# A change to a kernel

A Trainium2 kernel in raw Bass. Each change is traced through the code before it is run; then its result is given, and at the end why.

## The inputs

The reference program's inputs, by name, type and shape:

~~~text
x: float32 [128, 64, 128]
ctx_1024: float32 [128, 64, 128]
L0_ffn_gate_w: float32 [8, 128]
L0_ffn_w1: float32 [8, 128, 128]
L0_ffn_b1: float32 [8, 128]
L0_ffn_w2: float32 [8, 128, 128]
L0_ffn_b2: float32 [8, 128]
L0_ffn_w3: float32 [8, 128, 128]
L0_ffn_b3: float32 [8, 128]
L0_ffn_sw1: float32 [256, 128]
L0_ffn_sw2: float32 [256, 128]
L0_ffn_sw3: float32 [128, 256]
L1_xattn_Wq: float32 [128, 128]
L1_xattn_bq: float32 [128]
L1_xattn_qk_b: float32 [128]
L1_xattn_Wv: float32 [128, 128]
L1_xattn_bv: float32 [128]
L1_ffn_clip_x: float32 [1]
L1_ffn_clip_down: float32 [1]
L1_ffn_w_gate: float32 [352, 128]
L1_ffn_w_up: float32 [352, 128]
L1_ffn_w_down: float32 [128, 352]
~~~

## The kernel

This version passes the check below. Parts that the changes do not touch are left out, as marked.

~~~python
from contextlib import ExitStack
import concourse.bass as bass
from concourse import mybir
fp32 = mybir.dt.float32
fp32r = mybir.dt.float32r
bf16 = mybir.dt.bfloat16
i32 = mybir.dt.int32
ALU = mybir.AluOpType
ACT = mybir.ActivationFunctionType
AX = mybir.AxisListType
RMAX = bass.bass_isa.ReduceOp.max
P = 128
TOK = 8192
SEQ = 64
CH = 512
# ... lines 16 to 21 stand in the diff
EPS = 1e-5
QMAX = 127.0
MAGIC = 12582912.0
SPLIT = (0, 1, 2, 3, 4, 5, 6, 7)
WHOLE = tuple(e for e in range(E) if e not in SPLIT)
W1, W3, SW1, SW2, W2 = 0, 8, 16, 18, 20
NW = W2 + len(SPLIT)
# ... lines 29 to 31 left out
def build(nc, x, ctxT, wall, wfull, biases, b3rep, b3pick, gateT, wqT, wvT, wgu, wd, clips, ident, causal, down8, out):
# ... lines 33 to 36 left out
    with ExitStack() as ctx:
# ... lines 38 to 43 left out
        X = sb("X", [P, TOK])
        arena = sb("arena", [P, 3 * TOK])
        ctx_t = arena[:, 0:TOK]
        n2_t = arena[:, TOK:2 * TOK]
        misc = arena[:, 2 * TOK:3 * TOK]
        ctx_now, sm, xn, n2, n2_now = (misc[:, i * 1024:(i + 1) * 1024].rearrange("p (b n) -> p b n", b=2) for i in range(5))
        wstage = misc[:, 5120:5120 + W2 * P].rearrange("p (b n) -> p b n", n=P)
        cm = misc[:, 7680:7808]
        ones = misc[:, 7808:7936]
        wb = misc[:, 0:4096].rearrange("p (h t n) -> p h t n", h=2, t=TPC)
        m3 = misc[:, 4096:6144].rearrange("p (b n) -> p b n", b=4)
        prod = misc[:, 6144:8192].rearrange("p (b n) -> p b n", b=4)
        n3, n3_t, q_t, v_t, v_tok, pr_t, pr_flat = (
# ... lines 57 to 64 stand in the diff
        nl = sb("nl", [P, CH], fp32r)
        xh = sb("xh", [P, 4, CH], fp32r)
        xl = sb("xl", [P, 4, CH], fp32r)
# ... lines 68 to 72 left out
        w2stage = hid_b[:, 0:2, :].rearrange("p b n -> p (b n)")[:, 0:len(SPLIT) * P]\
            .rearrange("p (b n) -> p b n", n=P)
        gg = sb("gg", [P, 2, CH])
        work = sb("work", [P, 5 * CH])
        ga, zz, yy, yf = (work[:, i * CH:(i + 1) * CH] for i in range(4))
        wgu_f = work[:, 0:768].rearrange("p (b n) -> p b n", n=P)
        wd_f = work[:, 768:1152]
        wgu_q = work[:, 1152:1536].bitcast(bf16)
        wd_q = work[:, 1536:1728].bitcast(bf16)
        wd_diag = work[:, 1792:1920]
        b3a = work[0:24, 1920:2048]
# ... lines 84 to 89 stand in the diff
        g_mtr = work[:, 1536:1664].bitcast(bf16)
        g_mask = work[:, 2304:2432].bitcast(bf16)
        g_m = work[:, 2432:2464]
        g_r = work[:, 2464:2496]
# ... lines 94 to 103 left out
        b3s = sb("b3s", [P, E, P], bf16)
        pick = sb("pick", [24, 3 + E])
        bias = sb("bias", [P, 19])
        bqk = sb("bqk", [P, 1])
        gate_w = sb("gate_w", [P, E])
        wgq = sb("wgq", [P, 2 * NB_FFN * P], bf16)
        wdq = sb("wdq", [P, NB_FFN * P], bf16)
        wgu_s = sb("wgu_s", [P, 8])
        wgu_i = sb("wgu_i", [P, 8])
        down_scale = sb("down_scale", [P, P])
        id32 = sb("id32", [P, P])
        id16 = sb("id16", [P, P], bf16)
        d8 = sb("d8", [P, E])
        eps_t = sb("eps_t", [P, 1])
# ... lines 118 to 126 left out
        mv = [None, None] + [sb(f"mv{i}", [P, NT, 2]) for i in (2, 3)]
        sd = [None, None] + [sb(f"sd{i}", [P, NT]) for i in (2, 3)]
        rs = [None, None] + [sb(f"rs{i}", [P, NT]) for i in (2, 3)]
# ... lines 130 to 140 left out
        bank = [ctx.enter_context(nc.psum_tensor(f"bank{i}", [P, CH], fp32)) for i in range(8)]
# ... lines 142 to 145 left out
        wgu_pe = bank[7][:, :].bitcast(bf16)[:, 0:2 * NB_FFN * P]
        wd_pe = bank[3][:, :].bitcast(bf16)[:, 0:NB_FFN * P]
        down_pe = bank[3][:, 2 * P:3 * P]
# ... lines 149 to 157 left out
        LOADS = [(0, 1), (1, 1), (2, 2), (4, 4), (8, 8)]
        x_dma = [sem(f"x_dma{i}") for i in range(len(LOADS))]
        c_dma = [sem(f"c_dma{i}") for i in range(len(LOADS))]
# ... lines 161 to 174 left out
        S = {n: sem(n) for n in names}
# ... lines 176 to 184 left out
        def paired(engine, slot, lag, head=8, peeled=0):
# ... lines 186 to 190 left out
            for c in range(NCH - peeled, NCH + lag):
                slot(c, c % 2)
        def wait(engine, name, value):
            if not isinstance(value, int) or value > 0:
                engine.wait_ge(S[name], value)
# ... lines 196 to 216 stand in the diff
                for dram, tr, stored in ((weight_dram, g_tr, "weight_stored"), (mask_dram, g_mtr, "mask_stored")):
                    sp.dma_start(dram[rows, :].rearrange("(g p) k -> p g k", p=P), tr.rearrange("p (g k) -> p g k", k=P))\
                        .then_inc(S[stored], 16)
                sp.wait_ge(S["weight_stored"], 16 * (half + 1))
                sp.wait_ge(S["mask_stored"], 16 * (half + 1))
# ... lines 222 to 224 left out
            def broadcast(c, half):
                src = w_v[bass.ds(c, 1), :, half * 512:half * 512 + 512]
                src = src.rearrange("c t n -> (c t) n").partition_broadcast(P)
                sp.dma_start(wb[:, half, :, :], src).then_inc(S[f"wb_dma{half}"], 16)
            def masks(c):
                for part in range(3):
                    dst = mk[part * E:(part + 1) * E, bass.ds((c % 2) * CH, CH)].rearrange("e (t k) -> e t k", t=TPC)
                    src = k_v[bass.ds(c, 1), :, :, :].rearrange("c e t k -> (c e) t k")
                    sp.dma_start(dst, src).then_inc(S["mk_dma"], 16)
            sp.wait_ge(S["pool_consts"], 1)
            masks(0)
            sp.wait_ge(S["o_done"], NCH)
            broadcast(0, 0)
            sp.wait_ge(S["base_done"], NCH)
            sp.wait_ge(S["t2_done"], NCH)
            broadcast(0, 1)
            sp.wait_ge(S["mk_dma"], 48)
            masks(1)
            def hold(name, value):
                sp.wait_ge(S[name], value)
                sp.sem_inc(S["sp_held"], 1)
            def next_chunk(c):
                hold("xs_done", E * c - 4)
                broadcast(c, 0)
                hold("xs_done", E * c)
# ... lines 250 to 264 stand in the diff
                    .then_inc(S["out_dma"], 16)
            sp.wait_ge(S["out_dma"], 16 * NCH)
        @block.tensor
        def _(pe):
            mm = nc.tensor.matmul
# ... lines 270 to 283 stand in the diff
                    wait(pe, "sm_done", c - 1)
                    for t in range(TPC):
                        tile = ctx_now[:, p, t * P:(t + 1) * P]
                        last = mm(s_bank[p][:, t * P:(t + 1) * P], tile, tile, start=True, stop=True)
# ... lines 288 to 303 left out
                if has(c, 6):
                    wait(pe, "n2_copied", c - 5)
                    if isinstance(c, int) and c == 6:
                        wait(pe, "wprep_done", 1)
                    for t in range(TPC):
                        half = 1 if isinstance(c, int) and c - 6 >= NCH // 2 else 0
                        col = ((c - 6 - half * NCH // 2) * TPC + t) * E
# ... lines 311 to 316 stand in the diff
                pe.wait_ge(S["routed"], half + 1)
                for g in range(2):
                    cols = slice(g * P, (g + 1) * P)
                    nc.tensor.transpose(tr_bank[half][:, cols], g_a[:, cols], id32[:, :])
                    last = nc.tensor.transpose(mtr_bank[half][:, cols], g_mask[:, cols], id16[:, :])
# ... lines 322 to 330 left out
            def stage_b(c, e):
# ... lines 332 to 378 left out
                if e == 6 and has(c, 1):
                    wait(pe, "acc_done", E * c)
                    wait(pe, "g_done", 2 * c + 2 if here else 2 * NCH)
                    for t in range(TPC):
                        cols = slice(t * P, (t + 1) * P)
# ... lines 384 to 390 stand in the diff
            steps(pe, stage_b)
            def stage_c(c, p):
                if has(c):
# ... lines 394 to 400 left out
                    mm(bank[1][:, :], wv[:, :], ctx_t[:, bass.ts(c, CH)], start=True, stop=True).then_inc(S["vt_pe"], 1)
# ... lines 402 to 407 left out
                if has(c):
                    wait(pe, "n3t_done", c + 1)
                    wait(pe, "qt_done", c)
                    mm(bank[2][:, :], wq[:, :], n3_t[:, p, :], start=True, stop=True).then_inc(S["qt_pe"], 1)
# ... lines 412 to 418 left out
                if has(c, 2):
# ... lines 420 to 422 left out
                    for t in range(TPC):
                        cols = slice(t * P, (t + 1) * P)
                        last = mm(bank[6][:, cols], pr_t[:, p, cols], v_tok[:, p, cols], start=True, stop=True)
                    last.then_inc(S["o3_pe"], 1)
                if has(c):
                    wait(pe, "qt_done", c + 1)
                    wait(pe, "vt_done", c + 1)
                    wait(pe, "sub_done", c - 1)
                    for t in range(TPC):
                        for half in range(2):
                            cols = slice(t * P + half * SEQ, t * P + half * SEQ + SEQ)
                            last = mm(sc_bank[p][half * SEQ:(half + 1) * SEQ, t * SEQ:(t + 1) * SEQ], q_t[:, p, cols],
                                      v_t[:, p, cols], start=True, stop=True)
                    last.then_inc(S["sc_pe"], 1)
            pe.wait_ge(S["c_weights"], 32)
# ... lines 438 to 468 left out
        def _(act):
            A = nc.scalar.activation
# ... lines 471 to 475 left out
            def stage_a(c, p):
                if has(c, 1):
                    wait(act, "aggr1_done", c)
                    wait(act, "recip1", c - 2)
                    A(sd_a[:, 0, 1 - p, :], mv_a[:, 0, 1 - p, :, 1], ACT.Sqrt, bias=eps_t[:, :]).then_inc(S["sqrt1"], 1)
                if has(c):
                    wait(act, "landed", c + 1)
                    wait(act, "s_done", c - 1)
                    A(ctx_now[:, p, :], ctx_t[:, bass.ts(c, CH)], ACT.Copy).then_inc(S["ctx_copied"], 1)
                if has(c, 4):
                    wait(act, "aggr2_done", c - 3)
                    wait(act, "recip2", c - 5)
                    A(sd_a[:, 1, p, :], mv_a[:, 1, p, :, 1], ACT.Sqrt, bias=eps_t[:, :]).then_inc(S["sqrt2"], 1)
                if has(c, 6):
                    wait(act, "t2_done", c - 5)
                    wait(act, "logits_done", c - 7)
                    A(n2_now[:, p, :], t2_bank[p], ACT.Copy).then_inc(S["n2_copied"], 1)
                    A(n2_t[:, bass.ts(c - 6, CH)], t2_bank[p], ACT.Copy).then_inc(S["n2_stored"], 1)
                if has(c, 1):
                    wait(act, "nb1_done", c)
                    wait(act, "o_done", c - 2)
                    wait(act, "base_done", c - 2)
                    for t in range(TPC):
# ... lines 499 to 513 stand in the diff
                if isinstance(c, int) and c == 18:
                    copy_routes(0)
            def route_exp(half):
                act.wait_ge(S["shifted"], half + 1)
                A(g_sc, g_a, ACT.Exp).then_inc(S["exp_g"], 1)
            def copy_routes(half):
                act.wait_ge(S["route_t"], half + 1)
                A(g_tr, tr_bank[half], ACT.Copy)
                A(g_mtr, mtr_bank[half], ACT.Copy).then_inc(S["tr_copied"], 1)
            paired(act, stage_a, 6, peeled=2)
            route_exp(1)
            act.wait_ge(S["small_dma"], 112)
            A(sig[:, :], clip[:, :], ACT.Exp, scale=-1.0).then_inc(S["expclip"], 1)
            def stage_b(c, e):
# ... lines 528 to 531 left out
                if here and e in (3, 6):
# ... lines 533 to 535 left out
                    A(ga, bank[6][:, :], ACT.Silu).then_inc(S["ga_done"], 1)
                if e == 1 and has(c, 1):
                    wait(act, "z_done", c)
                    wait(act, "zz_added", c - 1)
                    A(zz, bank[6][:, :], ACT.Copy).then_inc(S["zz_done"], 1)
                k = (e - 3) % E
                if step_exists(c, e, 3):
                    wait(act, "p1_done", n - 2)
                    wait(act, "hl_done", n - 4)
                    A(hid_b[:, k % 2, :], p1_bank[k % 2], ACT.Silu, bias=bias[:, k:k + 1]).then_inc(S["silu_done"], 1)
                    if k in SPLIT:
                        wait(act, "p2_done", n - 6)
                        A(hh[:, k % 4, :], p1_bank[k % 2], ACT.Silu, bias=bias[:, k:k + 1]).then_inc(S["hh_done"], 1)
                if here:
                    wait(act, "xs_done", n + 1)
                    wait(act, "p3_done", n - 3)
                    A(xh[:, e % 4, :], xs[:, e % 2, :], ACT.Copy).then_inc(S["xh_done"], 1)
                if step_exists(c, e, 3):
# ... lines 554 to 568 stand in the diff
                if has(c):
                    wait(act, "t3_done", c + 1)
                    wait(act, "qt_pe", c - 1)
                    A(n3_t[:, p, :], bank[0][:, :], ACT.Copy).then_inc(S["n3t_done"], 1)
# ... lines 573 to 575 left out
                    A(v_t[:, p, :], bank[1][:, :], ACT.Identity, bias=bias[:, 18:19]).then_inc(S["vt_done"], 1)
                if has(c, 2):
                    wait(act, "pt_pe", c - 1)
                    wait(act, "o3_pe", c - 3)
                    A(pr_t[:, p, :], bank[4][:, :], ACT.Copy).then_inc(S["pt_done"], 1)
# ... lines 581 to 586 stand in the diff
                    for half in range(2):
                        rows = slice(half * SEQ, (half + 1) * SEQ)
                        A(pr[1 - p][rows, :, half * SEQ:(half + 1) * SEQ], sc[rows, 1 - p, :, :], ACT.Exp, scale=SCORE_SCALE)\
                            .then_inc(S["exp_done"], 1)
                if has(c, 1):
                    wait(act, "v_pe", c)
# ... lines 593 to 600 stand in the diff
                    for i, b in enumerate((2, 0, 1)):
                        wait(act, "gu_done", 3 * (c - 2) + i + 1)
                        if b == 2:
# ... lines 604 to 608 left out
                        if b == 2:
                            A(up_2, bank[6][:, :], ACT.Identity, scale=wgu_i[:, 5:6]).then_inc(S["up_done"], 1)
                if has(c, 1):
                    wait(act, "t4_done", c)
                    wait(act, "gu_done", 3 * (c - 2))
                    A(xq[:, 1 - p, :], t4_bank[1 - p], ACT.Copy).then_inc(S["xq_done"], 1)
            paired(act, stage_d1, 2, head=4)
            act.wait_ge(S["qs_dve"], 2)
            def stage_d2(c, p):
                if has(c, 2):
                    wait(act, "hmagic_done", c - 1)
                    wait(act, "down_done", c - 3)
                    A(hq[:, p, 2 * CH:3 * CH], arena[:, bass.ds(((c - 2) * 3 + 2) * CH, CH)], ACT.Identity,
                      bias=minus_magic_t[:, :]).then_inc(S["hq_act"], 1)
                if has(c):
                    wait(act, "hclamp_done", c + 1)
                    hid = arena[:, bass.ds(c * 3 * CH, 3 * CH)]
                    A(hid, hid, ACT.Identity, scale=qs[:, 1, 3:4], bias=magic_t[:, :]).then_inc(S["hmagic_done"], 1)
            paired(act, stage_d2, 2, head=4)
        @block.vector
# ... lines 629 to 651 stand in the diff
                last.then_inc(S[f"stat{norm + 1}_done"], 1)
            def stats_aggregate(norm, c):
                dve.wait_ge(S[f"stat{norm + 1}_done"], c + 1)
                dve.sem_inc(S["dve_held"], 1)
# ... lines 656 to 658 left out
            def stats_keep(norm, c):
                dve.wait_ge(S[f"aggr{norm + 1}_done"], c + 1)
                V.tensor_copy(mv[norm][:, bass.ds(c * TPC, TPC), :], mv_now[:, norm % 2, :, :]).then_inc(S[f"stats{norm + 1}"], 1)
# ... lines 662 to 664 left out
            def aggregate_a(norm, c, p, used):
# ... lines 666 to 668 left out
                dve.sem_inc(S["dve_held"], 1)
# ... lines 670 to 672 left out
            def stage_a(c, p):
# ... lines 674 to 682 left out
                if has(c, 1):
                    wait(dve, "recip1", c)
                    V.scalar_tensor_tensor(nb_a[:, 1 - p, :], mv_a[:, 0, 1 - p, :, 0], -1.0, rs_a[:, 0, 1 - p, :],
                                           ALU.mult, ALU.mult).then_inc(S["nb1_done"], 1)
                if has(c, 3):
# ... lines 688 to 690 left out
                    V.tensor_tensor(X[:, cols], X[:, cols], o_bank[1 - p], ALU.add).then_inc(S["x1_done"], 1)
                if has(c):
                    aggregate_a(0, c, p, ("sqrt1", "nb1_done"))
                if has(c, 1):
                    wait(dve, "s_done", c)
                    wait(dve, "o_done", c - 2)
                    V.tensor_tensor(tile4(sm[:, 1 - p, :]), tile4(s_bank[1 - p]), cm[:, :].rearrange("p (a n) -> p a n", a=1)
                                    .broadcast_to([P, TPC, P]), ALU.mult).then_inc(S["sm_done"], 1)
                if isinstance(c, int) and c in (15, 16, 17):
                    route(0, 2 * c - 29)
                if has(c, 4):
                    wait(dve, "sqrt2", c - 3)
                    wait(dve, "n2_done", c - 5)
                    V.reciprocal(rs_a[:, 1, p, :], sd_a[:, 1, p, :]).then_inc(S["recip2"], 1)
# ... lines 705 to 710 stand in the diff
            def link(instruction):
                count[0] += 1
                instruction.then_inc(S["route"], 1)
                dve.wait_ge(S["route"], count[0])
# ... lines 715 to 718 left out
            def route(half, part):
                first = d8[:, :].rearrange("p (a e) -> p a e", a=1).broadcast_to([P, HT, E])
                if part == 0:
                    dve.wait_ge(S["logits_done"], (half + 1) * NCH // 2)
                    dve.wait_ge(S["wprep_done"], 1)
                    dve.wait_ge(S["b3_ready"], 1)
# ... lines 725 to 728 left out
                    V.tensor_tensor(by_expert(g_a), logits, per_tile(g_m), ALU.subtract).then_inc(S["shifted"], 1)
# ... lines 730 to 734 left out
                if part in (2, 4):
                    src, hot = (g_sc, g_b) if part == 2 else (g_a, g_c)
# ... lines 737 to 739 left out
                if part in (3, 5):
                    hot = g_b if part == 3 else g_c
                    link(V.tensor_reduce(g_m, by_expert(hot), AX.X, ALU.max))
                    link(V.tensor_tensor(by_expert(hot), by_expert(hot), per_tile(g_m), ALU.is_equal))
                if part == 3:
                    link(V.scalar_tensor_tensor(g_a, g_b, -2.0, g_sc, ALU.mult, ALU.add))
                if part == 5:
                    link(V.tensor_tensor(g_b, g_b, g_c, ALU.add))
                if part == 6:
# ... lines 749 to 754 stand in the diff
                here = has(c)
                if here:
                    half = e // 4
# ... lines 758 to 760 left out
                    V.tensor_tensor(tile4(xs[:, e % 2, :]), tile4(n2_t[:, bass.ts(c, CH)]),
                                    wb[:, half, :, e % 4 * P:(e % 4 + 1) * P], ALU.mult).then_inc(S["xs_done"], 1)
# ... lines 763 to 768 left out
                if step_exists(c, e, 6):
# ... lines 770 to 773 left out
                    V.scalar_tensor_tensor(prod[:, k % 4, :], p2_bank[k % 2], bias[:, 8 + k:9 + k], m3[:, k % 4, :],
                                           ALU.add, ALU.mult).then_inc(S["prod_done"], 1)
                if here and e in (3, 6):
# ... lines 777 to 779 left out
                    V.tensor_tensor(gg[:, i, :], bank[7][:, :], ga, ALU.mult).then_inc(S["g_done"], 1)
                if e == 7 and chunk_follows(c):
                    wait(dve, "ab_done", 2 * (c + 1))
# ... lines 783 to 788 stand in the diff
                    link(V.reciprocal(sig[:, :], sig[:, :]))
                if e == 1 and has(c, 2):
                    wait(dve, "yt_done", c)
                    cols = bass.ts(c - 2, CH)
                    V.tensor_tensor(X[:, cols], X[:, cols], bank[7][:, :], ALU.add).then_inc(S["x2_done"], 1)
                if e == 2 and has(c, 2):
                    wait(dve, "x2_done", c)
                    stats_rows(2, c - 2)
# ... lines 797 to 811 stand in the diff
                    raw = sc_bank[1 - p].rearrange("p (t k) -> p t k", t=TPC)
                    V.tensor_reduce(mx[:, :], raw, AX.X, ALU.max).then_inc(S["max_done"], 1)
                x3 = X[:, bass.ts(c - 3, CH)] if has(c, 3) else None
                if has(c, 3):
                    wait(dve, "o3_pe", c - 2)
                    V.tensor_tensor(x3, x3, bank[6][:, :], ALU.add).then_inc(S["x3_done"], 1)
                if has(c, 1):
                    wait(dve, "max_done", c)
                    wait(dve, "exp_done", 2 * (c - 2))
                    V.tensor_tensor(sc[:, 1 - p, :, :], raw, mx[:, :].rearrange("p (t a) -> p t a", a=1)
                                    .broadcast_to([P, TPC, SEQ]), ALU.subtract).then_inc(S["sub_done"], 1)
# ... lines 823 to 829 left out
                if has(c, 1):
                    wait(dve, "exp_done", 2 * c)
                    wait(dve, "rinv_done", c - 1)
                    V.tensor_reduce(rsum[:, :], pr[1 - p], AX.X, ALU.add).then_inc(S["sum_done"], 1)
                if has(c, 3):
                    stats_keep(3, c - 3)
                if has(c, 1):
                    wait(dve, "sum_done", c)
# ... lines 838 to 844 stand in the diff
            dve.wait_ge(S["nb4_done"], 1)
            dve.wait_ge(S["row_mm_done"], NCH)
            steps_done = [0]
            def link_d(instruction):
                steps_done[0] += 1
                instruction.then_inc(S["qs_step"], 1)
# ... lines 851 to 859 left out
            V.tensor_reduce(qs[:, 0, 0:1], norm_mm[:, :, :].rearrange("p a t -> p (a t)"), AX.X, ALU.max,
                            apply_absolute_value=True).then_inc(S["qs_own"], 1)
# ... lines 862 to 866 left out
            def stage_d1(c, p):
# ... lines 868 to 872 left out
                if has(c, 3):
                    wait(dve, "h_done", 2 * (c - 2))
                    wait(dve, "h2_done", c - 2)
                    V.tensor_reduce(am[:, bass.ds(c - 3, 1)], arena[:, bass.ds((c - 3) * 3 * CH, 3 * CH)], AX.X, ALU.max,
                                    apply_absolute_value=True).then_inc(S["hmax_done"], 1)
# ... lines 878 to 896 left out
            def stage_d2(c, p):
# ... lines 898 to 900 left out
                if has(c, 2):
                    wait(dve, "hmagic_done", c - 1)
                    wait(dve, "down_done", c - 3)
                    V.tensor_scalar(hq[:, p, 0:2 * CH], arena[:, bass.ds((c - 2) * 3 * CH, 2 * CH)], MAGIC, None,
                                    ALU.subtract).then_inc(S["hq_dve"], 1)
                if has(c, 3):
                    wait(dve, "down_done", c - 2)
                    wait(dve, "added_done", c - 4)
                    V.tensor_tensor(tile4(scaled[:, 1 - p, :]), tile4(down_bank[1 - p]),
                                    down_scale[:, :].rearrange("p (a n) -> p a n", a=1).broadcast_to([P, TPC, P]),
                                    ALU.mult).then_inc(S["scaled_done"], 1)
            paired(dve, stage_d2, 3, head=6)
        @block.gpsimd
        def _(pool):
            G = nc.gpsimd
            G.memset(eps_t[:, :], EPS)
            G.memset(magic_t[:, :], MAGIC)
            G.memset(minus_magic_t[:, :], -MAGIC)
            G.memset(ones[:, :], 1.0)
            G.memset(mk[:, :], 0.0)
            G.memset(b3s[:, :, :], 0.0)
# ... lines 922 to 944 stand in the diff
                G.tensor_tensor(tile4(dst), tile4(X[:, bass.ts(c, CH)]), mean.broadcast_to([P, TPC, P]), ALU.subtract)\
                    .then_inc(S[centred], 1)
                pool.wait_ge(S[centred], c + 1)
                G.tensor_tensor(tile4(dst), tile4(dst), per_token(inverse), ALU.mult).then_inc(S[done], 1)
            def stage_a(c, p):
                if has(c):
# ... lines 951 to 965 stand in the diff
                    wait(pool, "silu_done", E * c + e + 1)
                    wait(pool, "hh_done", split_count(c, e))
                    wait(pool, "p2_done", E * c + e - 1)
                    G.tensor_tensor(hl[:, e % 2, :], hid_b[:, e % 2, :], hh[:, e % 4, :].bitcast(fp32),
                                    ALU.subtract).then_inc(S["hl_done"], 1)
                if step_exists(c, e, 4) and e != 4:
# ... lines 972 to 982 left out
                    G.tensor_tensor(yf if k == 7 else yy, prod[:, 0, :] if k == 1 else yy, prod[:, k % 4, :], ALU.add)\
                        .then_inc(S["acc_done"], 2 if k == 1 else 1)
                    if k == 4:
                        wait(pool, "acc_done", n + 1)
# ... lines 987 to 993 stand in the diff
            pool.wait_ge(S["recip3"], 1)
            def stage_c(c, p):
# ... lines 996 to 1001 stand in the diff
                    normalise(n3[:, p, :], mv[2][:, tiles, 0:1], rs[2][:, tiles], c, "centred2", "n3_done")
            paired(pool, stage_c, 3, head=4)
            pool.wait_ge(S["qs_own"], 1)
            G.partition_all_reduce(qs[:, 0, 1:2], qs[:, 0, 0:1], P, RMAX).then_inc(S["qs_all"], 1)
            pool.wait_ge(S["step_done"], 1)
            def stage_d1(c, p):
                if has(c):
                    tiles = bass.ts(c, TPC)
                    wait(pool, "norm_m_done", c - 1)
                    G.tensor_tensor(tile4(norm_q[:, p, :]), tile4(X[:, bass.ts(c, CH)]), per_token(step_scale[:, tiles]),
                                    ALU.mult).then_inc(S["scaled_x3"], 1)
                    wait(pool, "scaled_x3", c + 1)
                    G.tensor_tensor(tile4(norm_q[:, p, :]), tile4(norm_q[:, p, :]), per_token(step_bias[:, tiles]),
                                    ALU.add).then_inc(S["norm_q_done"], 1)
# ... lines 1016 to 1043 left out
def kernel(x, ctx_1024, L0_ffn_gate_w, L0_ffn_w1, L0_ffn_b1, L0_ffn_w2, L0_ffn_b2, L0_ffn_w3, L0_ffn_b3, L0_ffn_sw1,
# ... lines 1045 to 1066 left out
    ident = np.eye(P, dtype=f32)
    s, t = np.arange(P)[:, None], np.arange(P)[None, :]
    causal = ((s // SEQ == t // SEQ) & (s <= t)).astype(f32)
    down8 = np.tile(np.arange(E, 0, -1, dtype=f32), (P, 1))
    pick = np.zeros((3 * E, 3 + E), f32)
# ... lines 1072 to 1074 left out
    ins = dict(
        x=np.asarray(x).reshape(TOK, P), ctxT=ctx2, wall=wall, wfull=wfull, biases=biases,
        b3rep=np.concatenate([np.asarray(L0_ffn_b3)] * 3, axis=0), b3pick=pick, gateT=np.asarray(L0_ffn_gate_w).T,
        wqT=np.asarray(L1_xattn_Wq).T, wvT=np.asarray(L1_xattn_Wv).T, wgu=wgu.reshape(P, -1), wd=wd,
# ... lines 1079 to 1087 left out
~~~

## The check

Each version is built for the chip and then run in the instruction-level simulator with its race detector on. The run must end, and the outputs must be finite and agree with the reference within bounds. A version can fail by a data race, a semaphore race, a deadlock, NaN or inf, wrong values, a read of memory that it has not written, or a refusal by the build. The simulator fills memory that was never written with NaN and refuses most reads of bytes that still belong to an earlier tile. The race detector takes semaphore waits and drains, with what follows from them, as order. Queue order serves between TensorE's matmuls and transposes, except in the row-tile case below; on another engine it does not order a compute instruction's write after an earlier compute instruction's read, whatever the distance. It also counts as data races, when nothing orders them, two engines on one PSUM bank and 32-partition quadrant, reads included; two matmuls from different row tiles of one tiling mode into one bank and quadrant; and two Pool instructions in which different Q7 cores both read or both write the same 16 partitions, the cores being counted from each operand's start partition. A wait on an engine's compute instruction covers its earlier compute instructions. Most reads of SBUF or PSUM bytes last written under another tensor's name are refused, padding included.

## Change 1, to the kernel above

~~~diff
--- before.py
+++ after.py
@@ -16,6 +16,7 @@
 TPC = CH // P
 NCH = TOK // CH
 NT = TOK // P
+EARLY = NT - 2 * TPC
 E = 8
 NB_FFN = 3
 I_FFN = 352
@@ -57,8 +58,6 @@
             n2_t[:, i * 1024:(i + 1) * 1024].rearrange("p (b n) -> p b n", b=2) for i in range(7))
         pr = [tile4(pr_flat[:, p, :]) for p in range(2)]
         sc = n2_t[:, 7168:7680].rearrange("p (b t k) -> p b t k", b=2, t=TPC)
-        wq = n2_t[:, 7680:7808]
-        wv = n2_t[:, 7808:7936]
         wh = sb("wh", [P, NW, P], fp32r)
         wl = sb("wl", [P, NW, P], fp32r)
         nh = sb("nh", [P, CH], fp32r)
@@ -84,6 +83,8 @@
         b3b = work[0:24, 2048:2176]
         b3c = work[0:24, 2176:2304]
         b3h = work[0:24, 2304:2368].bitcast(bf16)
+        wq = work[:, 2048:2176]
+        wv = work[:, 2176:2304]
         HT = NT // 2
         GW = HT * E
         g_sc, g_b, g_c, g_tr, g_a = (work[:, first:first + GW] for first in (512, 768, 1536, 1792, 2048))
@@ -196,21 +197,29 @@
         block = ctx.enter_context(nc.Block())
         @block.sync
         def _(sp):
-            for i, (c0, n) in enumerate(LOADS):
+            def load(i):
+                c0, n = LOADS[i]
                 sp.dma_start(X[:, c0 * CH:(c0 + n) * CH].rearrange("p (t d) -> p t d", d=P),
                              x_v[:, c0 * TPC:(c0 + n) * TPC, :]).then_inc(x_dma[i], 16)
                 sp.dma_start(ctx_t[:, c0 * CH:(c0 + n) * CH], ctxT[:, c0 * CH:(c0 + n) * CH]).then_inc(c_dma[i], 16)
-                if i == 0:
-                    for dst, src in ((id32, ident), (cm, causal), (gate_w, gateT)):
-                        sp.dma_start(dst[:, :], src).then_inc(S["consts"], 16)
+            def arrived(i):
+                sp.wait_ge(x_dma[i], 16)
+                sp.wait_ge(c_dma[i], 16)
+                sp.sem_inc(S["landed"], LOADS[i][1])
+            load(0)
+            for dst, src in ((id32, ident), (cm, causal), (gate_w, gateT)):
+                sp.dma_start(dst[:, :], src).then_inc(S["consts"], 16)
+            load(1)
+            arrived(0)
+            load(2)
+            arrived(1)
+            load(3)
+            load(4)
             sp.dma_start(wstage, wall[:, 0:W2, :]).then_inc(S["weights_dma"], 16)
             sp.dma_start(w2stage, wall[:, W2:NW, :]).then_inc(S["weights_dma"], 16)
             sp.dma_start(wf[:, :, :], wfull).then_inc(S["weights_dma"], 16)
-            sp.wait_ge(S["consts"], 48)
-            for i, (c0, n) in enumerate(LOADS):
-                sp.wait_ge(x_dma[i], 16)
-                sp.wait_ge(c_dma[i], 16)
-                sp.sem_inc(S["landed"], n)
+            for i in range(2, len(LOADS)):
+                arrived(i)
             def store_routes(half):
                 sp.wait_ge(S["tr_copied"], half + 1)
                 rows = slice(half * GW, (half + 1) * GW)
@@ -250,15 +259,13 @@
                 broadcast(c, 1)
             next_chunk(1)
             store_routes(1)
+            sp.dma_start(wq, wqT).then_inc(S["c_weights"], 16)
+            sp.dma_start(wv, wvT).then_inc(S["c_weights"], 16)
             with sp.Fori(2, NCH) as c:
                 hold("mk_dma", 48 * c)
                 hold("p3_done", E * (c - 1))
                 masks(c)
                 next_chunk(c)
-            sp.wait_ge(S["nl_done"], NCH)
-            sp.wait_ge(S["xs_done"], E * NCH)
-            sp.dma_start(wq, wqT).then_inc(S["c_weights"], 16)
-            sp.dma_start(wv, wvT).then_inc(S["c_weights"], 16)
             with sp.Fori(0, NCH) as c:
                 hold("added_done", c + 1)
                 sp.dma_start(out_v[:, bass.ts(c, TPC), :], X[:, bass.ts(c, CH)].rearrange("p (t d) -> p t d", d=P))\
@@ -270,14 +277,15 @@
             pe.sem_inc(S["yt_done"], 1)
             pe.wait_ge(S["consts"], 48)
             pe.wait_ge(S["pool_consts"], 1)
-            pe.wait_ge(S["wgu_rounded"], 1)
-            for b in range(2 * NB_FFN):
-                nc.tensor.transpose(wgu_pe[:, b * P:(b + 1) * P], wgu_q[:, b * P:(b + 1) * P], id16[:, :])
-            pe.wait_ge(S["wd_rounded"], 1)
-            for b in range(NB_FFN):
-                nc.tensor.transpose(wd_pe[:, b * P:(b + 1) * P], wd_q[:, b * P:(b + 1) * P], id16[:, :])
-            pe.wait_ge(S["diag_done"], 1)
-            mm(down_pe, ones[:, :], wd_diag, start=True, stop=True).then_inc(S["wprep_pe"], 1)
+            def prepare_d():
+                pe.wait_ge(S["wgu_rounded"], 1)
+                for b in range(2 * NB_FFN):
+                    nc.tensor.transpose(wgu_pe[:, b * P:(b + 1) * P], wgu_q[:, b * P:(b + 1) * P], id16[:, :])
+                pe.wait_ge(S["wd_rounded"], 1)
+                for b in range(NB_FFN):
+                    nc.tensor.transpose(wd_pe[:, b * P:(b + 1) * P], wd_q[:, b * P:(b + 1) * P], id16[:, :])
+                pe.wait_ge(S["diag_done"], 1)
+                mm(down_pe, ones[:, :], wd_diag, start=True, stop=True).then_inc(S["wprep_pe"], 1)
             def stage_a(c, p):
                 if has(c):
                     wait(pe, "ctx_copied", c + 1)
@@ -311,6 +319,8 @@
                         last = mm(logits_bank[half][:, bass.ds(col, E)], n2_now[:, p, t * P:(t + 1) * P],
                                   gate_w[:, :], start=True, stop=True)
                     last.then_inc(S["logits_done"], 1)
+                if isinstance(c, int) and c == 3:
+                    prepare_d()
                 if isinstance(c, int) and c == 18:
                     transpose_routes(0)
             def transpose_routes(half):
@@ -384,7 +394,7 @@
                         last = nc.tensor.transpose(bank[7][:, cols], yf[:, cols], id32[:, :])
                     last.then_inc(S["yt_done"], 1)
             pe.wait_ge(S["wh_done"], 1)
-            pe.wait_ge(S["wl_done"], 3)
+            pe.wait_ge(S["wl_done"], 2)
             pe.wait_ge(S["b3_ready"], 1)
             pe.wait_ge(S["shifted"], 2)
             pe.wait_ge(S["tr_copied"], 1)
@@ -499,15 +509,16 @@
                         last = A(xn[:, 1 - p, t * P:(t + 1) * P], X[:, bass.ds(((c - 1) * TPC + t) * P, P)], ACT.Identity,
                                  scale=rs_a[:, 0, 1 - p, t:t + 1], bias=nb_a[:, 1 - p, t:t + 1])
                     last.then_inc(S["xn_done"], 1)
-                if isinstance(c, int) and c == 4:
+                if isinstance(c, int) and c == 5:
                     act.wait_ge(S["wprep_pe"], 1)
                     A(wgq[:, :], wgu_pe, ACT.Copy)
                     A(wdq[:, :], wd_pe, ACT.Copy)
                     A(down_scale[:, :], down_pe, ACT.Copy).then_inc(S["wprep_done"], 1)
-                if isinstance(c, int) and c in (14, 15):
+                if isinstance(c, int) and c == 14:
+                    route_exp(0)
+                if isinstance(c, int) and c in (16, 17):
                     act.wait_ge(S["weights_dma"], 48)
-                    if c == 14:
-                        route_exp(0)
+                    if c == 16:
                         A(wh[:, W2:NW, :], w2stage, ACT.Copy)
                     else:
                         A(wh[:, 0:W2, :], wstage, ACT.Copy).then_inc(S["wh_done"], 1)
@@ -554,15 +565,19 @@
                     wait(act, "p3_done", n - 2)
                     wait(act, "prod_done", n - 6)
                     A(m3[:, k % 4, :], p3_bank[k % 2], ACT.Copy).then_inc(S["m3_done"], 1)
+                if isinstance(c, int) and (c, e) == (NCH, 3):
+                    sqrt3(0)
                 if e == 6 and chunk_follows(c):
                     wait(act, "ab_done", 2 * (c + 1))
                     split_high(c + 1)
+            def sqrt3(part):
+                tiles = slice(0, EARLY) if part == 0 else slice(EARLY, NT)
+                act.wait_ge(S["stats3"], NCH if part else NCH - 2)
+                A(sd[2][:, tiles], mv[2][:, tiles, 1], ACT.Sqrt, bias=eps_t[:, :]).then_inc(S["sqrt3"], 1)
             def split_high(c):
                 A(nh[:, :], n2_t[:, bass.ts(c, CH)], ACT.Copy).then_inc(S["nh_done"], 1)
             split_high(0)
             steps(act, stage_b)
-            act.wait_ge(S["stats3"], NCH)
-            A(sd[2][:, :], mv[2][:, :, 1], ACT.Sqrt, bias=eps_t[:, :]).then_inc(S["sqrt3"], 1)
             act.wait_ge(S["bqk_done"], 1)
             act.wait_ge(S["pr_zero"], 1)
             def stage_c(c, p):
@@ -581,6 +596,8 @@
                 if has(c):
                     wait(act, "qt_pe", c + 1)
                     A(q_t[:, p, :], bank[2][:, :], ACT.Identity, bias=bqk[:, :]).then_inc(S["qt_done"], 1)
+                if isinstance(c, int) and c == 1:
+                    sqrt3(1)
                 if has(c, 1):
                     wait(act, "sub_done", c)
                     wait(act, "pt_pe", c - 2)
@@ -593,8 +610,9 @@
                     wait(act, "o3_pe", c - 2)
                     A(v_tok[:, 1 - p, :], bank[3][:, :], ACT.Copy).then_inc(S["v_done"], 1)
             paired(act, stage_c, 2, head=4)
-            act.wait_ge(S["stats4"], NCH)
-            A(sd[3][:, :], mv[3][:, :, 1], ACT.Sqrt, bias=eps_t[:, :]).then_inc(S["sqrt4"], 1)
+            for tiles, chunks in ((slice(0, EARLY), NCH - 2), (slice(EARLY, NT), NCH)):
+                act.wait_ge(S["stats4"], chunks)
+                A(sd[3][:, tiles], mv[3][:, tiles, 1], ACT.Sqrt, bias=eps_t[:, :]).then_inc(S["sqrt4"], 1)
             act.wait_ge(S["step_done"], 1)
             def stage_d1(c, p):
                 if has(c, 2):
@@ -629,23 +647,24 @@
         def _(dve):
             V = nc.vector
             dve.sem_inc(S["x2_done"], 1)
-            dve.wait_ge(S["small_dma"], 112)
-            V.tensor_reduce(wgu_s[:, 0:6], wgu_f, AX.X, ALU.max, apply_absolute_value=True)
-            V.tensor_reduce(wgu_s[:, 6:7], wd_f, AX.X, ALU.max, apply_absolute_value=True).then_inc(S["amax_done"], 1)
-            dve.wait_ge(S["amax_done"], 1)
-            V.tensor_scalar(wgu_s[:, 0:7], wgu_s[:, 0:7], 1e-30, 1.0 / QMAX, ALU.max, ALU.mult).then_inc(S["amax_done"], 1)
-            dve.wait_ge(S["amax_done"], 2)
-            V.reciprocal(wgu_i[:, 0:7], wgu_s[:, 0:7]).then_inc(S["wscale_done"], 1)
-            dve.wait_ge(S["wscale_done"], 1)
-            for b in range(2 * NB_FFN):
-                V.tensor_scalar(wgu_f[:, b, :], wgu_f[:, b, :], wgu_i[:, b:b + 1], MAGIC, ALU.mult, ALU.add)
-            V.tensor_scalar(wd_f, wd_f, wgu_i[:, 6:7], MAGIC, ALU.mult, ALU.add).then_inc(S["wscale_done"], 1)
-            dve.wait_ge(S["wscale_done"], 2)
-            V.tensor_scalar(wgu_q, work[:, 0:768], MAGIC, None, ALU.subtract).then_inc(S["wgu_rounded"], 1)
-            V.tensor_scalar(wd_q, wd_f, MAGIC, None, ALU.subtract).then_inc(S["wd_rounded"], 1)
-            dve.wait_ge(S["consts"], 48)
-            V.tensor_scalar(wd_diag, id32[:, :], wgu_s[:, 6:7], None, ALU.mult).then_inc(S["diag_done"], 1)
-            V.tensor_tensor(bqk[:, :], bias[:, 16:17], bias[:, 17:18], ALU.add).then_inc(S["bqk_done"], 1)
+            def prepare_d():
+                dve.wait_ge(S["small_dma"], 112)
+                V.tensor_reduce(wgu_s[:, 0:6], wgu_f, AX.X, ALU.max, apply_absolute_value=True)
+                V.tensor_reduce(wgu_s[:, 6:7], wd_f, AX.X, ALU.max, apply_absolute_value=True).then_inc(S["amax_done"], 1)
+                dve.wait_ge(S["amax_done"], 1)
+                V.tensor_scalar(wgu_s[:, 0:7], wgu_s[:, 0:7], 1e-30, 1.0 / QMAX, ALU.max, ALU.mult).then_inc(S["amax_done"], 1)
+                dve.wait_ge(S["amax_done"], 2)
+                V.reciprocal(wgu_i[:, 0:7], wgu_s[:, 0:7]).then_inc(S["wscale_done"], 1)
+                dve.wait_ge(S["wscale_done"], 1)
+                for b in range(2 * NB_FFN):
+                    V.tensor_scalar(wgu_f[:, b, :], wgu_f[:, b, :], wgu_i[:, b:b + 1], MAGIC, ALU.mult, ALU.add)
+                V.tensor_scalar(wd_f, wd_f, wgu_i[:, 6:7], MAGIC, ALU.mult, ALU.add).then_inc(S["wscale_done"], 1)
+                dve.wait_ge(S["wscale_done"], 2)
+                V.tensor_scalar(wgu_q, work[:, 0:768], MAGIC, None, ALU.subtract).then_inc(S["wgu_rounded"], 1)
+                V.tensor_scalar(wd_q, wd_f, MAGIC, None, ALU.subtract).then_inc(S["wd_rounded"], 1)
+                dve.wait_ge(S["consts"], 48)
+                V.tensor_scalar(wd_diag, id32[:, :], wgu_s[:, 6:7], None, ALU.mult).then_inc(S["diag_done"], 1)
+                V.tensor_tensor(bqk[:, :], bias[:, 16:17], bias[:, 17:18], ALU.add).then_inc(S["bqk_done"], 1)
             def stats_rows(norm, c):
                 for t in range(TPC):
                     last = V.bn_stats(stat[:, norm % 2, t, :], X[:, bass.ds((c * TPC + t) * P, P)])
@@ -705,6 +724,8 @@
                 if has(c, 3):
                     wait(dve, "x1_done", c - 2)
                     rows_a(1, c - 3)
+                if isinstance(c, int) and c == 1:
+                    prepare_d()
                 if isinstance(c, int) and c in (14, 15, 16, 17):
                     route(0, 2 * c - 28)
             count = [0]
@@ -749,6 +770,10 @@
                     V.tensor_tensor(g_a, g_sc, g_b, ALU.mult)
                     V.tensor_copy(g_mask, g_b).then_inc(S["routed"], 1)
             paired(dve, stage_a, 4, peeled=2)
+            dve.wait_ge(S["wh_done"], 1)
+            for stage, first, end in ((wstage, 0, W2), (w2stage, W2, NW)):
+                V.tensor_tensor(wl[:, first:end, :], stage, wh[:, first:end, :].bitcast(fp32), ALU.subtract)\
+                    .then_inc(S["wl_done"], 1)
             route(1, 0)
             def stage_b(c, e):
                 n = E * c + e
@@ -783,6 +808,8 @@
                     split_low(c + 1)
                 if isinstance(c, int) and c == 0 and e < 6:
                     route(1, e + 1)
+                if isinstance(c, int) and (c, e) == (NCH, 4):
+                    recip3(0)
                 if isinstance(c, int) and (c, e) == (0, 7):
                     dve.wait_ge(S["expclip"], 1)
                     link(V.tensor_scalar(sig[:, :], sig[:, :], 1.0, None, ALU.add))
@@ -797,15 +824,19 @@
                 if e == 3 and has(c, 2):
                     stats_aggregate(2, c - 2)
                     stats_keep(2, c - 2)
+            def recip3(part):
+                tiles = slice(0, EARLY) if part == 0 else slice(EARLY, NT)
+                dve.wait_ge(S["sqrt3"], part + 1)
+                V.reciprocal(rs[2][:, tiles], sd[2][:, tiles]).then_inc(S["recip3"], 1)
             def split_low(c):
                 wait(dve, "nh_done", c + 1)
                 V.tensor_tensor(nl[:, :], n2_t[:, bass.ts(c, CH)], nh[:, :].bitcast(fp32), ALU.subtract)\
                     .then_inc(S["nl_done"], 1)
             split_low(0)
             steps(dve, stage_b)
-            dve.wait_ge(S["sqrt3"], 1)
-            V.reciprocal(rs[2][:, :], sd[2][:, :]).then_inc(S["recip3"], 1)
             def stage_c(c, p):
+                if isinstance(c, int) and c == 1:
+                    recip3(1)
                 if has(c, 1):
                     wait(dve, "sc_pe", c)
                     wait(dve, "sub_done", c - 1)
@@ -838,7 +869,7 @@
                     wait(dve, "probs_done", c - 2)
                     V.reciprocal(rinv[:, 1 - p, :], rsum[:, :]).then_inc(S["rinv_done"], 1)
             paired(dve, stage_c, 3, head=4)
-            dve.wait_ge(S["sqrt4"], 1)
+            dve.wait_ge(S["sqrt4"], 2)
             V.reciprocal(rs[3][:, :], sd[3][:, :]).then_inc(S["recip4"], 1)
             dve.wait_ge(S["recip4"], 1)
             V.scalar_tensor_tensor(nb4[:, :], mv[3][:, :, 0], -1.0, rs[3][:, :], ALU.mult, ALU.mult).then_inc(S["nb4_done"], 1)
@@ -922,23 +953,24 @@
             pool.wait_ge(S["consts"], 48)
             G.tensor_copy(id16[:, :], id32[:, :]).then_inc(S["pool_consts"], 1)
             pool.wait_ge(S["pool_consts"], 1)
-            count = [0]
-            def link(instruction):
-                count[0] += 1
-                instruction.then_inc(S["b3_step"], 1)
-                pool.wait_ge(S["b3_step"], count[0])
-            pool.wait_ge(S["small_dma"], 112)
-            link(G.tensor_copy(b3h[:, :], b3a))
-            link(G.tensor_tensor(b3b, b3a, b3h[:, :], ALU.subtract))
-            link(G.tensor_scalar(b3c, b3h[:, :], pick[:, 0:1], None, ALU.mult))
-            for part in (1, 2):
-                link(G.tensor_copy(b3h[:, :], b3b))
-                link(G.tensor_tensor(b3b, b3b, b3h[:, :], ALU.subtract))
-                link(G.tensor_scalar(b3a, b3h[:, :], pick[:, part:part + 1], None, ALU.mult))
-                link(G.tensor_tensor(b3c, b3c, b3a, ALU.add))
-            for e in range(E):
-                last = G.tensor_scalar(b3s[0:24, e, :], b3c, pick[:, 3 + e:4 + e], None, ALU.mult)
-            last.then_inc(S["b3_ready"], 1)
+            def prepare_b3():
+                count = [0]
+                def link(instruction):
+                    count[0] += 1
+                    instruction.then_inc(S["b3_step"], 1)
+                    pool.wait_ge(S["b3_step"], count[0])
+                pool.wait_ge(S["small_dma"], 112)
+                link(G.tensor_copy(b3h[:, :], b3a))
+                link(G.tensor_tensor(b3b, b3a, b3h[:, :], ALU.subtract))
+                link(G.tensor_scalar(b3c, b3h[:, :], pick[:, 0:1], None, ALU.mult))
+                for part in (1, 2):
+                    link(G.tensor_copy(b3h[:, :], b3b))
+                    link(G.tensor_tensor(b3b, b3b, b3h[:, :], ALU.subtract))
+                    link(G.tensor_scalar(b3a, b3h[:, :], pick[:, part:part + 1], None, ALU.mult))
+                    link(G.tensor_tensor(b3c, b3c, b3a, ALU.add))
+                for e in range(E):
+                    last = G.tensor_scalar(b3s[0:24, e, :], b3c, pick[:, 3 + e:4 + e], None, ALU.mult)
+                last.then_inc(S["b3_ready"], 1)
             def per_token(ap):
                 return ap.rearrange("p (t a) -> p t a", a=1).broadcast_to([P, TPC, P])
             def normalise(dst, mean, inverse, c, centred, done):
@@ -951,15 +983,12 @@
                     wait(pool, "xn_done", c + 1)
                     cols = bass.ts(c, CH)
                     G.tensor_tensor(X[:, cols], X[:, cols], xn[:, p, :], ALU.add).then_inc(S["base_done"], 1)
+                if isinstance(c, int) and c == 1:
+                    prepare_b3()
                 if has(c, 3):
                     wait(pool, "recip2", c - 2)
                     wait(pool, "t2_done", c - 4)
                     normalise(n2[:, 1 - p, :], mv_a[:, 1, 1 - p, :, 0:1], rs_a[:, 1, 1 - p, :], c - 3, "centred1", "n2_done")
-                if isinstance(c, int) and c in (16, 17, 18):
-                    pool.wait_ge(S["wh_done"], 1)
-                    low = slice((c - 16) * W2 // 2, (c - 15) * W2 // 2) if c < 18 else slice(W2, NW)
-                    stage = wstage[:, low, :] if c < 18 else w2stage
-                    G.tensor_tensor(wl[:, low, :], stage, wh[:, low, :].bitcast(fp32), ALU.subtract).then_inc(S["wl_done"], 1)
             paired(pool, stage_a, 3, peeled=2)
             def stage_b(c, e):
                 if e in SPLIT and has(c):
@@ -987,7 +1016,6 @@
                         wait(pool, "zz_done", chunk + 1)
                         G.tensor_tensor(yy, yy, zz, ALU.add).then_inc(S["zz_added"], 1)
             steps(pool, stage_b)
-            pool.wait_ge(S["x2_done"], NCH + 1)
             pool.wait_ge(S["xl_done"], E * NCH)
             pool.wait_ge(S["nh_done"], NCH)
             G.memset(pr_flat, 0.0).then_inc(S["pr_zero"], 1)
@@ -996,6 +1024,8 @@
                 if has(c, 3):
                     wait(pool, "rinv_done", c - 2)
                     G.tensor_tensor(pr[1 - p], pr[1 - p], per_token(rinv[:, 1 - p, :]), ALU.mult).then_inc(S["probs_done"], 1)
+                if isinstance(c, int) and c == 3:
+                    pool.wait_ge(S["recip3"], 2)
                 if has(c):
                     wait(pool, "t3_done", c - 1)
                     tiles = bass.ts(c, TPC)
~~~

### Trace

1. Hunks in order.
 - `EARLY = NT - 2 * TPC` = 64 - 8 = 56 tiles (chunks 0 to 13).
 - `wq`, `wv` move from `n2_t` to `work[:, 2048:2304]`.
 - SP: loads interleaved with `arrived(i)`; the `consts` wait before `landed` goes; the `wq`/`wv` DMAs move to just after `store_routes(1)`, without the `nl_done` and `xs_done` waits.
 - PE: `prepare_d` (banks 7 and 3) moves to c == 3; `wl_done` 3 becomes 2.
 - ACT: `wprep` copies move to c == 5, `wh` copies to 16 and 17; `sqrt3` and `sqrt4` are split in two.
 - DVE: `prepare_d` at c == 1; `wl` made here in two instructions; `recip3` split at (NCH, 4) and stage_c c == 1; `sqrt4` wait 2.
 - Pool: `prepare_b3` at c == 1; `wl` work gone; the wait `x2_done >= NCH + 1` gone; `recip3 >= 2` awaited at stage_c c == 3.

2. Do `wq`/`wv` land on live bytes? GW = 32 * 8 = 256, so `g_a` is 2048:2304, exactly the new range. SP first waits in `store_routes(1)` for `tr_copied` 2; that follows `route_t`, after the PE transposes of `g_a`, after `routed` from DVE, after its last `g_a` write. ACT's Exp read of `g_a` is earlier than the same `tr_copied`. `b3b`, `b3c` are Pool's and precede `b3_ready`, which route(0, 0) awaits. `ga, zz, yy, yf` end at 2048. PE waits `c_weights` 32. Aliases in lines 94 to 103 are left out; the printed users are ordered.

3. Who relied on `consts` through `landed`? DVE reads `cm` at c == 1 before `prepare_d` waits for it. That read follows `wait(dve, "s_done", c)`, and PE does its first matmul only after `pe.wait_ge(S["consts"], 48)`. `landed` still counts 1, 2, 4, 8, 16, all from SP. This one closes.

4. Can `prepare_d` hang or clobber a bank? DVE at c == 1 waits only DMAs; PE at c == 3 waits DVE; ACT at c == 5 waits `wprep_pe`; PE's `wprep_done` wait stays at c == 6. Head 8 unrolls these trips. Banks 3 and 7 were previously held from before c == 0 until ACT's c == 4 copy with no wait on PE that covers it before c == 5, so trips 0 to 4 keep off them. `down_pe` takes columns 256:384, `wd_pe` 192 words. No cycle appears.

5. `wl` on DVE. ACT's c == 17 copy increments `wh_done` after the c == 16 copy. DVE then reads `wstage` (misc 5120:7680) and `w2stage` (`hid_b`). The next writers are `m3`, `prod`, `hid_b`; all follow `p3_done`, `p2_done` or `p1_done` of PE, which starts stage_b after `wl_done` 2. ACT at c == 17 needs nothing DVE does later, so no deadlock. `nl` shows the same fp32r output form on DVE.

6. `prepare_b3` touches work 1920:2368, DVE's preparation 0:1920. All operands start at partition 0. The DVE route waits `b3_ready`. Disjoint or ordered.

7. `sqrt3(0)` at (16, 3) waits `stats3` 14, given by DVE at (15, 3) for chunk 13. DVE's `recip3(0)` at (16, 4) follows it. `sqrt3(1)` is in ACT stage_c at c == 1, after `q_t` of that trip; DVE's `recip3(1)` waits for it, Pool for 2 at c == 3. Chunk 14 is first normalised later. Tiles 0:56 and 56:64 are disjoint. ACT's path to `sqrt3(1)` needs Pool chunks 0 and 1 only, so no cycle. `sqrt4` counts to 2, as DVE waits.

8. What did the old full `recip3` and the `x2_done` wait also order? DVE's last stage_b pieces are `V.tensor_tensor(X[:, cols], X[:, cols], bank[7][:, :], ALU.add)` for chunk 15 at (17, 1), and its statistics at (17, 2) and (17, 3). Previously Pool's first `n3` came after `x2_done` 17 and after a reciprocal that needed `stats3` 16. Now Pool passes with `recip3` 1, from DVE at (16, 4). The `xl_done` and `nh_done` counts end with chunk 15's `xs` work, before (17, 1). So stage_c may start on PE while DVE still has to read `bank[7]`.

9. Does stage_c write bank 7? Its printed banks are 0 (t3), 1 (v), 2 (q), 3 (`v_tok`), 4 (`pr_t`), 6 (o3). `sc_bank[0]` and `sc_bank[1]` are defined in lines left out. Each takes 256 columns, so could both be halves of bank 5? PE writes sc of chunk 1 after `wait(pe, "sub_done", c - 1)` with value 0, while DVE may still read chunk 0 in `sc_bank[0]`. One bank would be a PE/DVE conflict in the passing kernel; the Trainium skill's PSUM page states that a pair of engines collides per bank and quadrant even on disjoint columns. Sharing a printed bank meets similar unsynchronised ACT reads. Two separate banks remain: 5 and 7.

10. Run it with `sc_bank[1]` as bank 7. PE at c = 1 waits `qt_done` 2, `vt_done` 2, `sub_done` 0. `qt_done` 2 is incremented before `sqrt3(1)`, so its `stats3` 16 wait does not reach PE. `n3_done` 2 leads to `recip3` 1, DVE at (16, 4). `pr_zero` adds `xl_done` and `nh_done`. `c_weights` comes from SP long before. No link reaches DVE's (17, 1) read. If bank 7 is `sc_bank[0]`, the trip is c = 0 and the gap is the same. PE's own order covers `yt` before sc, but not the DVE read between them. Lines 394 to 400 could hold another wait, but their visible role is t3 and its counts.

11. Is X itself hurt? Chunks 0 to 13 are complete at `recip3` 1; 14 and 15 wait for 2. `pr_flat` is covered by `xl_done`, which follows the last `xs`, itself after `nl` on DVE. Only the bank is open.

12. Weighing: deadlock, stale data and alias questions close. The PE score write into bank 7 against DVE's last `x2` read of bank 7 has lost its only ordering. The usual timing probably keeps the values right, yet the detector judges by waits. The forecast is a data race; the residual doubt is the unseen bank assignment.

Verdict before the run: it fails with a data race (chance of passing: 17 in 100).

### Result

The version failed with a data race.

~~~text
PsumBankConflict: PSUM bank conflict (core 0): PE WRITE(bank7) and the earlier DVE READ(bank7) both use PSUM bank 7, partitions 0-31, and nothing orders them: the earlier instruction is DVE instruction #977 and engine PE is only synchronized with DVE instructions through #976.
Prior Instruction I-3919 : DVE TensorTensor wait:S[yt_done]>=17 out=[dt.float32@X_set+7680:[[8192, 128], [1, 512]]] in=[dt.float32@X_set+7680:[[8192, 128], [1, 512]], dt.float32@bank7_set:[[512, 128], [1, 512]]] op=AluOpType.add  update:S[x2_done]++1
Current Instruction I-1225 :  PE Matmult wait:S[vt_done]>=2 out=[dt.float32@bank7_set:[[512, 64], [1, 64]]] in=[dt.float32@arena_set+11776:[[24576, 128], [1, 64]], dt.float32@arena_set+10752:[[24576, 128], [1, 64]]] start_tensor_calc=True stop_tensor_calc=True tile_size=(128, 64) tile_position=(0, 0) 
~~~

## Trying a fix

Steps 8 to 10 already found this fault. PE's score matmul at c = 1 (`vt_done` >= 2) writes bank7; DVE #977, `yt_done` >= 17, reads it for `x2_done`, and PE knows DVE only through #976. Removing Pool's `x2_done` wait exposed it. PE needs that count before this write; waiting there lets chunk 0 start.

~~~diff
--- before.py
+++ after.py
@@ -439,4 +439,6 @@
                     wait(pe, "vt_done", c + 1)
                     wait(pe, "sub_done", c - 1)
+                    if isinstance(c, int) and c == 1:
+                        pe.wait_ge(S["x2_done"], NCH + 1)
                     for t in range(TPC):
                         for half in range(2):
~~~

`x2_done` starts with one increment and gains 16, so 17 covers DVE's last read of bank 7 before PE's first score write there. DVE reaches that read on `yt_done` 17, which PE gives in stage_b, so no cycle forms. The other printed bank readers of stage_b precede the last `yt`. The remaining risk is a later fault hidden by this one, perhaps in the aliases of `work` that are left out. Chance of passing: 84 in 100.

The patched version passed the check.

The run confirms that nothing else stops this version in the check; it was not run on a chip. The wait cures the fault and leaves the early start: PE gives up only overlap of its chunk 1 scores, and what follows them, with the last residual add. "Removing Pool's `x2_done` wait exposed it" is incomplete: ACT's wait for `stats3` 16 before its stage_c, and the single `recip3` behind it, still ordered the pair, so the split of both was needed too.

## Why change 1 failed

The deciding rule is the check's and that of the Trainium skill's PSUM page: two engines on one bank and quadrant need a semaphore order. Three orders protected the score write before the change: Pool's wait `pool.wait_ge(S["x2_done"], NCH + 1)`, the single reciprocal after `stats3` 16, and ACT's own wait for `stats3` 16 before its stage_c, which reached PE through `qt_done`. The change took away all three. On a chip an actual overlap would also do harm (`PSUM_COLLISION`, wrong reads); whether timing makes them overlap there was not run.

The trace in hindsight. Steps 8 to 10 decided it. Step 9's elimination to banks 5 and 7 rested on left-out definitions; the message puts `sc_bank[1]` in bank 7. Step 10 left open an unseen wait in PE's stage_c; the result settles that none orders this pair. Step 4 and the alias part of step 2 rested partly on left-out lines; the patched version leaves both as they were, and it passed. One sentence of step 9 is false as a general claim: that sharing a printed bank meets unsynchronised ACT reads. PE waits `qt_done` and `vt_done` c + 1 before the scores, so ACT's reads of banks 2 and 1 are already ordered there, and the printed reader of bank 6 in stage_c is DVE. Step 8 did not list ACT's `stats3` wait, and "its only ordering" in step 12 is wrong: three orders were lost. "Waits only DMAs" in step 4 leaves out DVE's waits on its own `amax_done` and `wscale_done`, which cannot hang because earlier DVE instructions raise them.

To carry over. When a phase-boundary wait is dropped or split so that the next phase starts early, list every PSUM bank the next phase reads or writes and check that the previous phase's last accesses to the same bank and quadrant on other engines are still ordered before it by some remaining wait or drain.
